# A change to a kernel

A Trainium2 kernel in raw Bass. Each change is traced through the code before it is run; then its result is given, and at the end why.

## The inputs

The reference program's inputs, by name, type and shape:

~~~text
x: float32 [50000, 128]
src: int32 [25000]
dst: int32 [25000]
edge_attr_16: float32 [25000, 16]
L0_gnn_W1: float32 [128, 256]
L0_gnn_b1: float32 [256]
L0_gnn_W2: float32 [256, 128]
L0_gnn_b2: float32 [128]
L1_gnn_w1l: float32 [128, 128]
L1_gnn_b1l: float32 [128]
L1_gnn_w1r: float32 [128, 128]
L1_gnn_w2l: float32 [128, 128]
L1_gnn_b2l: float32 [128]
L1_gnn_w2r: float32 [128, 128]
L2_gnn_lin_w: float32 [3, 128, 128]
L2_gnn_edge_w1: float32 [3, 16, 128]
L2_gnn_edge_b1: float32 [3, 128]
L2_gnn_edge_w2: float32 [3, 128, 128]
L2_gnn_edge_b2: float32 [3, 128]
L2_gnn_bias: float32 [3, 128]
L2_gnn_ln_w: float32 [3, 128]
L2_gnn_ln_b: float32 [3, 128]
L3_gnn_W_in: float32 [128, 128]
L3_gnn_a_src_in: float32 [2, 64]
L3_gnn_a_dst_in: float32 [2, 64]
L3_gnn_b_in: float32 [128]
L3_gnn_W_h: float32 [2, 128, 128]
L3_gnn_a_src_h: float32 [2, 2, 64]
L3_gnn_a_dst_h: float32 [2, 2, 64]
L3_gnn_b_h: float32 [2, 128]
L3_gnn_W_out: float32 [128, 128]
L3_gnn_a_src_out: float32 [2, 64]
L3_gnn_a_dst_out: float32 [2, 64]
L3_gnn_b_out: float32 [128]
~~~

## The kernel

This version passes the check below. Parts that the changes do not touch are left out, as marked.

~~~python
import concourse.bass as bass
from concourse import mybir
from contextlib import ExitStack
P = 128
N = 50000
E = 25000
D = 128
ED = 16
T = -(-E // P)
EP = T * P
QUADS = T // 4
QR = 4 * P
HALF = T // 2
NROW = EP + N
GW = D + 2
# ... lines 16 to 20 left out
KINDS = ["X", "C1", "C2", "S1", "S2", "LA", "LA", "LB", "GA", "GA", "GA", "GZ"]
class Steps:
    def __init__(self, sem, order, by=1, start=0, stages=KINDS, turns=QUADS):
        self.sem, self.order, self.by, self.start, self.stages, self.turns = sem, order, by, start, stages, turns
    def at(self, stage, turn, step=None):
        names = self.order.get(self.stages[stage], ())
        before = self.turns * sum(len(self.order.get(k, ())) for k in self.stages[:stage])
        k = 0 if step is None else names.index(step) + 1
        return turn * (self.by * len(names)) + (self.start + self.by * (before + k))
    def last(self, stage, turn, step):
        return self.at(stage, turn, step) - self.by * len(self.order[self.stages[stage]])
def gnn_program(nc, a, out):
    f32, i32 = mybir.dt.float32, mybir.dt.int32
    ALU, ACT, AX = mybir.AluOpType, mybir.ActivationFunctionType, mybir.AxisListType
    ds = bass.ds
    ctx = ExitStack()
    with ctx:
# ... lines 38 to 59 left out
        linw = sb("linw", [P, 3, D])
        ew1 = sb("ew1", [ED, 3, D])
# ... lines 62 to 66 left out
        WX = sb("WX", [P, 4, GW + 2])
        gb_c = sb("gb_c", [P, 4])
        b2_r, b2l_r, lnw_r, lnb_r, gout_r, c2_r = (
# ... lines 70 to 94 left out
        NV = sb("NV", [P, 4, T])
# ... lines 96 to 101 left out
        S = sb("S", [P, 4, P])
# ... lines 103 to 106 left out
        U = sb("U", [P, 4, D])
        GN = sb("GN", [P, 4, D])
        UT = sb("UT", [P, QR])
        OT = sb("OT", [P, QR])
        H1T = sb("H1T", [P, 2, QR])
        RO = sb("RO", [P, 4, GW])
# ... lines 113 to 115 left out
        sd, rs, nb = (sb(n, [P, 4]) for n in ("sd", "rs", "nb"))
# ... lines 117 to 119 left out
        eat = sb("eat", [ED, QR])
# ... lines 121 to 145 left out
        PS = ctx.enter_context(nc.psum_tensor("PS", [P, 8, 512], f32))
        def bank(b, w=D, k=4):
            return PS[:, b, 0:k * w].rearrange("p (j c) -> p j c", j=k)
        def pair(b, w=GW):
            return PS[:, b:b + 2, :].rearrange("p b (j c) -> p (b j) c", j=2)[:, :, 0:w]
        def wide(v, n):
            return v.unsqueeze(2).to_broadcast([v.shape[0], v.shape[1], n])
        def on4(v):
            return v.unsqueeze(1).to_broadcast([P, 4, D])
# ... lines 155 to 174 left out
        def psteps(name, order, by=1):
            return [Steps(sem(f"{name}{b}"), {"P": order}, by, 0, ["P"], PLAIN_TURNS) for b in (0, 1)]
# ... lines 177 to 183 left out
        q_st = {t: psteps(f"q_st{t}_", (t,), 16) for t in ("t1", "t2", "t3", "t4", "t8", "t9", "t10", "t11", "out")}
        AGG = ("C1", "C2", "S1", "S2", "LA", "LB", "GA", "GZ")
        four = ("t3", "t2", "t1", "t0")
        def steps(name, order, by=1, start=0):
            return Steps(sem(name), order, by, start)
        idxed = steps("idxed", {k: ("slots",) for k in KINDS})
        gat = [steps(f"gat{j}", {k: ("rows",) for k in KINDS}, 16) for j in range(4)]
# ... lines 191 to 197 left out
        eas = steps("eas", {k: ("attr",) for k in ("LA", "LB")}, 16)
        st_t = steps("st_t", {k: ("table",) for k in KINDS if k != "GZ"}, 16)
        st_x = steps("st_x", {k: ("rows",) for k in ("X", "C2", "S1", "S2", "LB")}, 16)
        st_o = [steps(f"st_o{j}", {"GZ": ("rows",)}, 16) for j in range(4)]
        vd = steps("vd", {
            "X": ("copy", "stats", "aggr", "rs", "nb"),
            "C1": ("own", "comb", "h1b"),
            "C2": ("own", "comb", "bias", "x", "stats", "aggr", "rs", "nb"),
            "S1": ("comb", "rB"),
            "S2": ("comb", "x", "stats", "aggr", "rs", "nb"),
            "LA": ("comb", "stats", "aggr", "rs", "nb"),
            "LB": ("comb", "stats", "aggr", "rs", "nb", "lnw", "lnb", "x", "stats2", "aggr2", "rs2", "nb2"),
            "GA": ("den", "comb", "dene", "rden", "norm"),
            "GZ": ("den", "comb", "dene", "rden", "norm", "bias", "x")})
        pd = steps("pd", {
            "C1": ("uT", "h1a", "h1b", "rows"), "S1": ("oT", "uT", "hT", "rA", "rB"), "S2": ("gT", "rows"),
# ... lines 214 to 222 stand in the diff
        m_p = Steps(sem("m_p"), {"mid": ("scan", "rowmax", "getmax", "rowown", "getown", "tile")}, 1, 0, ["mid"], 0)
        m_v = Steps(sem("m_v"), {"mid": ("es", "max", "maxes", "own", "owns", "power", "weights")}, 1, 0, ["mid"], 0)
        m_a = Steps(sem("m_a"), {"mid": ("exp",)}, 1, 0, ["mid"], 0)
        m_idx = sem("m_idx")
        ATTENTION = [s for s, k in enumerate(KINDS) if k in ("GA", "GZ")]
        OWN_SRC = {1: TAB[1], 2: TAB[2], 3: TAB[3], 4: SELF, 8: TAB[8], 9: TAB[9], 10: TAB[10], 11: TAB[11]}
        X_SRC = {2: XR[0], 4: XR[2], 7: XR[4], 11: XR[7]}
        X_DST = {0: XR[0], 2: XR[2], 3: SELF, 4: XR[4], 7: XR[7]}
        STAGES = list(enumerate(KINDS))
        LAST = QUADS - 1
        def quad_rows(t, Q):
            return t[ds(Q * QR, QR), :].rearrange("(j p) c -> p j c", p=P)
        def plain_rows(t, base):
            return t[ds(base, QR), :].rearrange("(p j) c -> p j c", j=4)
        def stage_stored(eng, s):
            for st in (st_t, st_x):
                if KINDS[s] in st.order:
                    eng.wait_ge(st.sem, st.at(s, LAST, st.order[KINDS[s]][-1]))
# ... lines 241 to 277 left out
        def attention_middle(dve, v, link, s):
# ... lines 279 to 283 left out
            dve.wait_ge(m_free.sem, m_free.at(s, LAST, "t0"))
            v.tensor_copy(ES[:, :, :], G[:, :, D:GW].rearrange("p t h -> p h t")).then_inc(m_v.sem, 1)
# ... lines 286 to 369 left out
        def _(sp):
# ... lines 371 to 383 left out
            with sp.Fori(0, LAST) as n:
                sp.wait_ge(e_tr, n)
                sp.dma_start(ea_in[:, :, :], ea[ds(n * QR, QR), :].rearrange("(p j) c -> p j c", j=4)).then_inc(e_ld, 16)
                alone(sp, (e_cp, n + 1))
                sp.dma_start(EAT[:, ds(n * QR, QR)], eat[:, :]).then_inc(e_st, 16)
            sp.dma_start(ea_last[0:(E - LAST * QR) // 4, :, :],
                         ea[LAST * QR:E, :].rearrange("(p j) c -> p j c", j=4)).then_inc(e_ld, 16)
            sp.wait_ge(e_cp, QUADS)
            sp.dma_start(EAT[:, LAST * QR:EP], eat[:, :]).then_inc(e_st, 16)
            sp.wait_ge(e_st, 16 * QUADS)
            def plain(m, bases):
# ... lines 395 to 397 left out
                def keep(name, tab, b, ready, rows, shift=EP):
# ... lines 399 to 401 left out
                    sp.dma_start(plain_rows(tab, bases[b] + shift), rows).then_inc(q_st[name][b].sem, 16)
                for b in (0, 1):
                    keep("t1", TAB[1], b, (q_a[b].sem, q_a[b].at(0, m, "g1")), PGN[b])
                for b in (0, 1):
                    keep("t2", TAB[2], b, (q_a[b].sem, q_a[b].at(0, m, "t1")), PRO[b][0][:, :, 0:D])
                for b in (0, 1):
                    keep("t3", TAB[3], b, (q_a[b].sem, q_a[b].at(0, m, "g2")), PGN[b])
                for b in (0, 1):
                    keep("t4", TAB[4], b, (q_a[b].sem, q_a[b].at(0, m, "rA")), PRO[b][1][:, :, 0:D])
# ... lines 411 to 421 left out
            for s, kind in STAGES:
                if s:
                    stage_stored(sp, s - 1)
                def quad(n):
                    return LAST - n if isinstance(n, int) else n * (-1) + LAST
                def load_attr(n):
                    alone(sp, (pd_e.sem, pd_e.at(s, n) if isinstance(n, int) and n == 0 else pd_e.last(s, n, "rT")))
                    sp.dma_start(eat[:, :], EAT[:, ds(quad(n) * QR, QR)]).then_inc(eas.sem, 16)
                def load(n):
                    first = isinstance(n, int) and n == 0
                    if kind in own.order:
                        used, step = {"C1": (vd, "own"), "C2": (vd, "own"), "S1": (pd, "oT")}.get(kind, (vd, "comb"))
                        sp.wait_ge(used.sem, used.at(s, n) if first else used.last(s, n, step))
                        w = GW if kind in hself.order else D
                        sp.dma_start(OWN[:, :, 0:w], quad_rows(OWN_SRC[s], quad(n))).then_inc(own.sem, 16)
# ... lines 437 to 480 stand in the diff
            g.memset(ident[:, :], 0.0).then_inc(c_pool, 1)
            g.iota(iota_row[:, :], [[1, P]], base=0, channel_multiplier=0,
                   allow_small_or_imprecise_dtypes=True).then_inc(c_pool, 1)
            g.memset(eps[:, :], LN_EPS).then_inc(c_pool, 1)
            g.memset(ones_row[:, :], 1.0).then_inc(c_pool, 1)
            pool.wait_ge(c_pool, 4)
            g.affine_select(out=ident[:, :], in_=ident[:, :], compare_op=ALU.not_equal, fill=1.0, base=0,
                            pattern=[[-1, P]], channel_multiplier=1).then_inc(c_pool, 1)
# ... lines 489 to 507 left out
            g.memset(GN[:, :, :], 0.0).then_inc(pd.sem, 4)
            pool.wait_ge(p_ready, 1)
            pool.wait_ge(p_fill, 16)
            with pool.Fori(0, QUADS) as n:
                for j in range(4):
                    pool.wait_ge(n_sc[j], n * 16)
                g.tensor_copy(idx_slot[:, 0:4], idx_dst[:, ds(n * 4, 4)]).then_inc(n_idx, 1)
                g.tensor_copy(node_slot[:, :, :], node_val[:, ds(n * 4, 4), :]).then_inc(n_val, 1)
# ... lines 516 to 522 left out
            with pool.Fori(0, QUADS) as n:
                g.tensor_copy(idx_slot[:, 0:4], idx_src[:, ds(n * 4, 4)]).then_inc(n_idx, 1)
# ... lines 525 to 530 left out
                g.tensor_copy(node_src[:, ds(n * 4, 4), :], node_slot[:, :, :]).then_inc(n_cp, 1)
                pool.wait_ge(n_cp, n + 1)
            def gather_quad(s, table, idx, w, n, half):
                Q4 = n * (-4) + 4 * LAST
# ... lines 535 to 538 left out
                g.tensor_copy(idx_slot[:, at:at + 4], idx[:, ds(Q4, 4)]).then_inc(idxed.sem, 1)
# ... lines 540 to 559 left out
            for s, kind in STAGES[1:]:
# ... lines 561 to 566 left out
                def messages(n):
                    Q4 = n * (-4) + 4 * LAST
# ... lines 569 to 571 left out
                    g.tensor_copy(G[:, ds(Q4, 4), D:GW],
                                  PT[:, 0:2, ds(Q4, 4)].rearrange("p h j -> p j h")).then_inc(mprod.sem, 1)
                def own_rows(n):
                    Q4 = n * (-4) + 4 * LAST
                    pool.wait_ge(own.sem, own.at(s, n, "rows"))
# ... lines 577 to 580 left out
                    if kind == "GZ":
                        for j in range(4):
                            pool.wait_ge(st_o[j].sem, st_o[j].at(s, n))
                        g.tensor_copy(idx_slot[:, 0:4], idx_dst[:, ds(Q4, 4)]).then_inc(m_idx, 1)
# ... lines 585 to 597 left out
        def _(dve):
# ... lines 599 to 700 left out
            def plain(m):
# ... lines 702 to 716 left out
                    dve.wait_ge(q_a[b].sem, q_a[b].at(0, m, "t1"))
# ... lines 718 to 735 left out
                for t, r, before in ((8, 0, "t2"), (9, 1, "t4"), (10, 0, "t8"), (11, 1, "t9")):
                    for b in (0, 1):
# ... lines 738 to 741 left out
                        v.tensor_copy(PRO[b][r], pair(4 * b + 2)).then_inc(q.sem, 1)
                for b in (0, 1):
                    q = q_v[b]
                    dve.wait_ge(q_a[b].sem, q_a[b].at(0, m, "g3"))
                    v.tensor_tensor(PXT[b], PXT[b], on4(gout_r[:, :]), ALU.add).then_inc(q.sem, 1)
# ... lines 747 to 762 left out
            v.tensor_scalar(te2[:, :], te2[:, :], -1.0, 1.0, ALU.mult, ALU.add).then_inc(p_va, 1)
# ... lines 764 to 770 left out
            def select(s, n, j):
                Q4 = n * (-4) + 4 * LAST
                weight = {"C": wgcn, "S": winv}.get(KINDS[s][0])
                dve.wait_ge(agg.sem, agg.last(s, n, f"t{0 if j == 3 else j}"))
                if j == 3:
                    v.tensor_tensor(LO[:, :, :], iota_row[0:1, :].unsqueeze(1).to_broadcast([1, 4, P]),
                                    wide(relL[:, ds(Q4, 4)], P), ALU.is_equal)
                if weight is None:
                    i = v.tensor_scalar(S[:, j, :], iota_row[:, :], rel[:, ds(Q4 + j, 1)], None, ALU.is_equal)
                else:
                    i = v.tensor_scalar(S[:, j, :], iota_row[:, :], rel[:, ds(Q4 + j, 1)], weight[:, ds(Q4 + j, 1)],
                                        ALU.is_equal, ALU.mult)
                i.then_inc(sel.sem, 1)
            def message(s, n, j):
                if j == 3:
                    dve.wait_ge(pd_e.sem, pd_e.at(s, n, "em"))
                dve.wait_ge(gat[j].sem, gat[j].at(s, n, "rows"))
                v.scalar_tensor_tensor(MP[:, j, 0:D], M[:, j, 0:D], wl2[:, ds(n * (-4) + (4 * LAST + j), 1)],
                                       bank(5)[:, j, :], ALU.mult, ALU.add).then_inc(mprod.sem, 1)
            def step(s, n, ins, name, *meanwhile):
                ins.then_inc(vd.sem, 1)
                for work in meanwhile:
                    work()
                alone(dve, (vd.sem, vd.at(s, n, name)))
# ... lines 795 to 803 left out
            def coef(s, n, k="", w1_=()):
                dve.wait_ge(ad.sem, ad.at(s, n, "sd" + k))
                step(s, n, v.reciprocal(rs[:, :], sd[:, :]), "rs" + k, *w1_)
                v.scalar_tensor_tensor(nb[:, :], mv[:, :, 0], -1.0, rs[:, :], ALU.mult, ALU.mult).then_inc(vd.sem, 1)
            def aggregated(s, n):
                dve.wait_ge(agg.sem, agg.at(s, n, "t0"))
                dve.wait_ge(carry.sem, carry.at(s, n, "t0"))
            A4ps = PS[:, 0:4, 0:D]
            def finish(s, kind, n, ahead):
                Q4 = n * (-4) + 4 * LAST
                s3, s2, s1, s0 = ahead
                if kind in ("C1", "C2"):
                    dve.wait_ge(own.sem, own.at(s, n, "rows"))
                    if kind == "C1":
                        dve.wait_ge(pd.sem, pd.last(s, n, "uT"))
                    else:
                        dve.wait_ge(st_x.sem, st_x.at(s, n))
                        dve.wait_ge(ad.sem, ad.at(s, n))
# ... lines 822 to 824 left out
                if kind == "C1":
                    v.tensor_tensor(U[:, :, :], A4ps, U[:, :, :], ALU.add).then_inc(vd.sem, 1)
                    for work in (s3, s2, s1, s0):
                        work()
                    dve.wait_ge(pd.sem, pd.at(s, n, "h1b"))
                    v.tensor_scalar(H1T[:, 1, :], PS[:, 6, :], b1[:, 1:2], 0.0, ALU.add, ALU.max).then_inc(vd.sem, 1)
                elif kind == "C2":
                    step(s, n, v.tensor_tensor(U[:, :, :], A4ps, U[:, :, :], ALU.add), "comb", s3)
                    step(s, n, v.tensor_tensor(U[:, :, :], U[:, :, :], on4(b2_r[:, :]), ALU.add), "bias", s2)
                    dve.wait_ge(xin.sem, xin.at(s, n, "rows"))
# ... lines 835 to 837 left out
                elif kind == "S1":
                    dve.wait_ge(pd.sem, pd.last(s, n, "uT"))
                    aggregated(s, n)
                    v.tensor_copy(U[:, :, :], A4ps).then_inc(vd.sem, 1)
                    for work in (s3, s2, s1, s0):
                        work()
                    dve.wait_ge(pd.sem, pd.at(s, n, "rB"))
                    dve.wait_ge(st_x.sem, st_x.at(s, n))
                    v.tensor_tensor(RB[:, :, :], bank(4), on4(b2l_r[:, :]), ALU.add).then_inc(vd.sem, 1)
                elif kind == "S2":
                    dve.wait_ge(own.sem, own.at(s, n, "rows"))
                    dve.wait_ge(st_x.sem, st_x.at(s, n))
                    dve.wait_ge(ad.sem, ad.last(s, n, "g"))
                    aggregated(s, n)
                    step(s, n, v.tensor_tensor(U[:, :, :], A4ps, OWN[:, :, 0:D], ALU.add), "comb", s3)
                    dve.wait_ge(xin.sem, xin.at(s, n, "rows"))
# ... lines 854 to 857 left out
                elif kind in ("LA", "LB"):
                    dve.wait_ge(ad.sem, ad.last(s, n, "n" if kind == "LA" else "g"))
# ... lines 860 to 865 left out
                else:
                    aggregated(s, n)
                    ps = PT[:, 2:4, ds(Q4, 4)].rearrange("p h j -> p j h")
                    v.tensor_tensor(den[:, :, :], PS[:, 0:4, D:GW], ps, ALU.add).then_inc(vd.sem, 1)
                    dve.wait_ge(hself.sem, hself.at(s, n, "own"))
                    if kind == "GA":
                        dve.wait_ge(pd.sem, pd.last(s, n, "uT"))
                    step(s, n, v.tensor_tensor(U[:, :, :], A4ps, OWN[:, :, 0:D], ALU.add), "comb", s3)
                    step(s, n, v.tensor_scalar_add(den[:, :, :], den[:, :, :], 1e-16), "dene", s2)
                    step(s, n, v.reciprocal(den[:, :, :], den[:, :, :]), "rden", s1)
                    for h in (0, 1):
                        uh = U[:, :, 64 * h:64 * h + 64]
                        i = v.tensor_tensor(uh, uh, wide(den[:, :, h], 64), ALU.mult)
                    if kind == "GA":
                        i.then_inc(vd.sem, 1)
                        s0()
                    else:
                        step(s, n, i, "norm", s0)
                        step(s, n, v.tensor_tensor(U[:, :, :], U[:, :, :], on4(gout_r[:, :]), ALU.add), "bias")
                        dve.wait_ge(xin.sem, xin.at(s, n, "rows"))
                        for j in range(4):
                            dve.wait_ge(st_o[j].sem, st_o[j].at(s, n))
# ... lines 888 to 894 stand in the diff
                sums(s, n, U, "2")
                coef(s, n, "2")
            for s, kind in STAGES:
                if kind == "X":
                    with dve.Fori(0, QUADS) as n:
                        for j in (3, 2, 1, 0):
                            dve.wait_ge(gat[j].sem, gat[j].at(s, n, "rows"))
                        dve.wait_ge(st_x.sem, st_x.at(s, n))
                        dve.wait_ge(ad.sem, ad.at(s, n))
                        step(s, n, v.tensor_copy(U[:, :, :], M[:, :, 0:D]), "copy")
                        sums(s, n, U)
                        coef(s, n)
                    continue
                if kind in hself.order:
                    with dve.Fori(0, QUADS) as n:
                        Q4 = n * (-4) + 4 * LAST
                        for j in (3, 2, 1, 0):
                            dve.wait_ge(gat[j].sem, gat[j].at(s, n, "rows"))
# ... lines 913 to 923 stand in the diff
                    select(s, 0, j)
                if kind in ("LA", "LB"):
                    for j in (3, 2, 1, 0):
                        message(s, 0, j)
                with dve.Fori(0, LAST) as n:
                    quad(n, True)
                quad(LAST, False)
        @block.tensor
        def _(pe):
            def turn(o, i):
                k = i.shape[0]
                return nc.tensor.transpose(o, i, ident[0:k, 0:k])
            def mm(o, l, r, start=True, stop=True):
                return nc.tensor.matmul(o, l, r, start=start, stop=stop)
# ... lines 938 to 964 left out
            pe.wait_ge(e_cp, LAST)
# ... lines 966 to 968 left out
            def turn4(o, rows):
                for j in range(4):
                    i = turn(o[:, P * j:P * j + P], rows[:, j, :])
                return i
            def rows4(o, hT, w):
                for j in range(4):
                    i = mm(o[:, j, :], hT[:, P * j:P * j + P], w)
                return i
            def plain(m):
                for b in (0, 1):
                    pe.wait_ge(q_v[b].sem, q_v[b].at(0, m))
                    pe.wait_ge(q_a[b].sem, q_a[b].at(0, m, "g1"))
                    turn4(PS[:, 4 * b], PGN[b]).then_inc(q_p[b].sem, 1)
                for b in (0, 1):
                    pe.wait_ge(q_a[b].sem, q_a[b].at(0, m, "gT1"))
                    mm(PS[:, 4 * b + 1], w1[:, 0:P], PTT[b]).then_inc(q_p[b].sem, 1)
                    mm(PS[:, 4 * b + 2], w1[:, P:2 * P], PTT[b]).then_inc(q_p[b].sem, 1)
# ... lines 986 to 992 left out
                for b in (0, 1):
                    pe.wait_ge(q_a[b].sem, q_a[b].at(0, m, "g2"))
                    turn4(PS[:, 4 * b], PGN[b]).then_inc(q_p[b].sem, 1)
                for b in (0, 1):
                    pe.wait_ge(q_a[b].sem, q_a[b].at(0, m, "gT2"))
                    mm(PS[:, 4 * b + 1], w1r[:, :], PTT[b]).then_inc(q_p[b].sem, 1)
                for b in (0, 1):
                    pe.wait_ge(q_a[b].sem, q_a[b].at(0, m, "h2"))
                    rows4(bank(4 * b + 2), PHT[b][:, 0, :], w2l[:, :]).then_inc(q_p[b].sem, 1)
                    rows4(bank(4 * b + 3), PHT[b][:, 0, :], w2r[:, :]).then_inc(q_p[b].sem, 1)
                for b in (0, 1):
                    pe.wait_ge(q_a[b].sem, q_a[b].at(0, m, "g3"))
                    turn4(PS[:, 4 * b], PGN[b]).then_inc(q_p[b].sem, 1)
                for l, hT, at in ((0, lambda b: PTT[b], "gT3"), (1, lambda b: PHT[b][:, 0, :], "h8"),
                                  (2, lambda b: PHT[b][:, 1, :], "h9"), (3, lambda b: PHT[b][:, 0, :], "h10")):
                    for b in (0, 1):
                        pe.wait_ge(q_a[b].sem, q_a[b].at(0, m, at))
                        if l < 3:
                            mm(PS[:, 4 * b + 1], WX[:, l, 0:D], hT(b)).then_inc(q_p[b].sem, 1)
                        if l:
                            pe.wait_ge(q_v[b].sem, q_v[b].at(0, m, f"r{7 + l}"))
                        rows4(pair(4 * b + 2), hT(b), WX[:, l, 0:GW]).then_inc(q_p[b].sem, 1)
            with pe.Fori(0, PLAIN_TURNS - 1) as m:
                plain(m)
# ... lines 1017 to 1026 stand in the diff
                for j in range(4):
                    i = mm(bank(5)[:, j, :], H1T[:, 0, P * j:P * j + P], ew2[:, l, :], False, j == 3)
                i.then_inc(pd_e.sem, 1)
            def tile(s, n, j):
                kind = KINDS[s]
                w = GW if kind in hself.order else D
                if j == 3:
                    if kind in hself.order:
                        pe.wait_ge(mprod.sem, mprod.at(s, n, "quad"))
                    pe.wait_ge(vd.sem, vd.last(s, n, "comb"))
                A = PS[:, j, 0:w]
                pe.wait_ge(sel.sem, sel.at(s, n, f"t{j}"))
                if kind in hself.order:
                    mm(A, S[:, j, :], G[:, ds(n * (-4) + (4 * LAST + j), 1), :].rearrange("p t c -> p (t c)"), True, False)
                elif kind in ("LA", "LB"):
                    pe.wait_ge(mprod.sem, mprod.at(s, n, f"t{j}"))
                    mm(A, S[:, j, :], MP[:, j, 0:D], True, False)
                else:
                    pe.wait_ge(gat[j].sem, gat[j].at(s, n, "rows"))
                    mm(A, S[:, j, :], M[:, j, 0:D], True, False).then_inc(m_free.sem, 1)
                pe.wait_ge(carry.sem, carry.at(s, n) + (3 - j))
                mm(A, LO[:, j, :], C[:, 0:w], False, True).then_inc(agg.sem, 1)
            def finish(s, kind, n, ahead):
                t3, t2, t1, t0 = ahead
# ... lines 1051 to 1054 left out
                if kind == "C1":
                    pe.wait_ge(vd.sem, vd.at(s, n, "comb"))
                    turn4(PS[:, 4], U).then_inc(pd.sem, 1)
                    t3()
                    pe.wait_ge(ad.sem, ad.at(s, n, "uT"))
                    mm(PS[:, 5, :], w1[:, 0:P], UT[:, :]).then_inc(pd.sem, 1)
                    mm(PS[:, 6, :], w1[:, P:2 * P], UT[:, :]).then_inc(pd.sem, 1)
                    t2()
                    pe.wait_ge(ad.sem, ad.at(s, n, "h1a"))
# ... lines 1064 to 1069 left out
                    i.then_inc(pd.sem, 1)
                    t0()
                elif kind == "C2":
                    for t in ahead:
                        t()
                elif kind == "S1":
                    pe.wait_ge(own.sem, own.at(s, n, "rows"))
                    turn4(PS[:, 5], OWN[:, :, 0:D]).then_inc(pd.sem, 1)
                    pe.wait_ge(vd.sem, vd.at(s, n, "comb"))
                    turn4(PS[:, 4], U).then_inc(pd.sem, 1)
                    t3()
                    pe.wait_ge(ad.sem, ad.at(s, n, "uT"))
                    mm(PS[:, 6, :], w1l[:, :], UT[:, :], True, False)
                    mm(PS[:, 6, :], w1r[:, :], OT[:, :], False, True).then_inc(pd.sem, 1)
                    t2()
                    pe.wait_ge(ad.sem, ad.at(s, n, "hT"))
                    rows4(bank(7), H1T[:, 0, :], w2l[:, :]).then_inc(pd.sem, 1)
# ... lines 1087 to 1099 stand in the diff
                    pe.wait_ge(ad.sem, ad.at(s, n, "n"))
                    turn4(PS[:, 6], GN).then_inc(pd.sem, 1)
                    t1()
                    pe.wait_ge(ad.sem, ad.at(s, n, "nT"))
# ... lines 1104 to 1116 stand in the diff
                    pe.wait_ge(vd.sem, vd.at(s, n, "norm"))
                    turn4(PS[:, 4], U).then_inc(pd.sem, 1)
                    t1()
                    pe.wait_ge(ad.sem, ad.at(s, n, "uT"))
                    half_rows(pair(6, GW + 2), OT[:, :], WX[:, s - 7, :], (0, 1))
# ... lines 1122 to 1148 stand in the diff
                return nc.scalar.activation(o, i, fn, **kw)
            nc.scalar.preload_act_table(ACT.Sqrt)
            act.wait_ge(c_pool, 5)
            with act.Fori(0, QUADS) as n:
                act.wait_ge(e_tr, n + 1)
                act.wait_ge(e_st, n * 16)
                f(eat[:, :].rearrange("c (p j) -> c j p", j=4),
                  PS[0:ED, 7, :].rearrange("c (j p) -> c j p", j=4), ACT.Copy).then_inc(e_cp, 1)
            act.wait_ge(p_va, 1)
            f(sd[:, 0:1], te4[:, 0:1], ACT.Sqrt, bias=eps[:, :]).then_inc(p_a, 1)
            act.wait_ge(c_load, LOADED)
            def norm(m, b, k, before):
                act.wait_ge(q_v[b].sem, q_v[b].at(0, m, f"aggr{k}"))
                f(PSD[b], PMV[b][:, :, 1], ACT.Sqrt, bias=eps[:, :]).then_inc(q_a[b].sem, 1)
            def apply(m, b, k, st):
                act.wait_ge(q_v[b].sem, q_v[b].at(0, m, f"nb{k}"))
# ... lines 1165 to 1168 left out
            def plain(m):
                for k in (1, 2, 3):
                    for b in (0, 1):
                        norm(m, b, k, None)
                    for b in (0, 1):
                        st = q_st["t1" if k == 2 else "t3"][b]
                        apply(m, b, k, (st.sem, st.at(0, m, st.order["P"][0]) if k > 1 else st.at(0, m)))
                    for b in (0, 1):
                        act.wait_ge(q_p[b].sem, q_p[b].at(0, m, f"gT{k}"))
                        f(PTT[b], PS[:, 4 * b, :], ACT.Copy).then_inc(q_a[b].sem, 1)
                    if k == 1:
                        for b in (0, 1):
                            act.wait_ge(q_p[b].sem, q_p[b].at(0, m, "h1a"))
                            f(PHT[b][:, 0, :], PS[:, 4 * b + 1, :], ACT.Relu, bias=b1[:, 0:1]).then_inc(q_a[b].sem, 1)
                        for b in (0, 1):
                            act.wait_ge(q_p[b].sem, q_p[b].at(0, m, "t1"))
                            st = q_st["t10"][b]
                            act.wait_ge(st.sem, st.at(0, m))
                            f(PRO[b][0][:, :, 0:D], bank(4 * b + 3), ACT.Copy).then_inc(q_a[b].sem, 1)
                    elif k == 2:
                        for b in (0, 1):
                            act.wait_ge(q_p[b].sem, q_p[b].at(0, m, "h2"))
                            f(PHT[b][:, 0, :], PS[:, 4 * b + 1, :], ACT.Relu, bias=b1l[:, 0:1]).then_inc(q_a[b].sem, 1)
                        for b in (0, 1):
                            act.wait_ge(q_p[b].sem, q_p[b].at(0, m, "rA"))
# ... lines 1194 to 1196 left out
                            f(PRO[b][1][:, :, 0:D], bank(4 * b + 2), ACT.Copy).then_inc(q_a[b].sem, 1)
                    else:
                        for l, name in ((0, "h8"), (1, "h9"), (2, "h10")):
                            for b in (0, 1):
                                act.wait_ge(q_p[b].sem, q_p[b].at(0, m, name))
                                f(PHT[b][:, l % 2, :], PS[:, 4 * b + 1, :], ACT.Relu,
                                  bias=gb_c[:, l:l + 1]).then_inc(q_a[b].sem, 1)
            with act.Fori(0, PLAIN_TURNS - 1) as m:
                plain(m)
            plain(PLAIN_TURNS - 1)
            act.wait_ge(p_va, 2)
            f(te3[:, :], te3[:, :], ACT.Sqrt)
            f(te4[:, :], te4[:, :], ACT.Sqrt).then_inc(p_a, 1)
# ... lines 1210 to 1219 stand in the diff
                f(H1T[:, 0, :], PS[:, 4, :], ACT.Relu, bias=eb1[:, s - 5:s - 4]).then_inc(ad_e.sem, 1)
            def carried(s, n, *tiles):
                w = GW if KINDS[s] in hself.order else D
                for j in tiles:
                    act.wait_ge(agg.sem, agg.at(s, n, f"t{j}"))
                    f(C[:, 0:w], PS[0:1, j, 0:w], ACT.Copy).then_inc(carry.sem, 1)
            def finish(s, kind, n, ahead):
                Q4 = n * (-4) + 4 * LAST
                def out_rows():
                    act.wait_ge(st_t.sem, st_t.at(s, n))
                    act.wait_ge(pd.sem, pd.at(s, n, "rA" if kind == "S1" else "rows"))
                    f(RO[:, :, 0:D], bank(7), ACT.Copy).then_inc(ad.sem, 1)
                if kind == "C2":
                    ahead(3, 2, 1, 0)
                    sqrts(s, n)
                    act.wait_ge(st_t.sem, st_t.at(s, n))
                    scaled(s, n, ACT.Relu)
                elif kind == "C1":
                    act.wait_ge(pd.sem, pd.at(s, n, "uT"))
                    f(UT[:, :], PS[:, 4, :], ACT.Copy).then_inc(ad.sem, 1)
                    ahead(3)
                    act.wait_ge(pd.sem, pd.at(s, n, "h1a"))
                    f(H1T[:, 0, :], PS[:, 5, :], ACT.Relu, bias=b1[:, 0:1]).then_inc(ad.sem, 1)
                    ahead(2, 1, 0)
                    out_rows()
                elif kind == "S1":
                    act.wait_ge(pd.sem, pd.at(s, n, "oT"))
                    f(OT[:, :], PS[:, 5, :], ACT.Copy).then_inc(ad.sem, 1)
                    act.wait_ge(pd.sem, pd.at(s, n, "uT"))
                    f(UT[:, :], PS[:, 4, :], ACT.Copy).then_inc(ad.sem, 1)
                    ahead(3)
                    act.wait_ge(pd.sem, pd.at(s, n, "hT"))
                    f(H1T[:, 0, :], PS[:, 6, :], ACT.Relu, bias=b1l[:, 0:1]).then_inc(ad.sem, 1)
                    ahead(2, 1, 0)
                    out_rows()
                elif kind == "S2":
# ... lines 1256 to 1282 stand in the diff
                    f(OT[:, :], PS[:, 4, :], ACT.Relu, bias=gb_c[:, s - 8:s - 7]).then_inc(ad.sem, 1)
# ... lines 1284 to 1295 stand in the diff
                        sqrts(s, n)
                        act.wait_ge(st_t.sem, st_t.at(s, n))
                        scaled(s, n, ACT.Relu)
# ... lines 1299 to 1314 stand in the diff
        "L2_gnn_bias", "L2_gnn_ln_w", "L2_gnn_ln_b", "L3_gnn_W_in", "L3_gnn_a_src_in", "L3_gnn_a_dst_in",
        "L3_gnn_b_in", "L3_gnn_W_h", "L3_gnn_a_src_h", "L3_gnn_a_dst_h", "L3_gnn_b_h", "L3_gnn_W_out",
        "L3_gnn_a_src_out", "L3_gnn_a_dst_out", "L3_gnn_b_out"]
def kernel(**inputs):
    import numpy as _np
    import concourse.bacc as _bacc
    from concourse.bass_utils import run_bass_kernel_spmd as _run
    nc = _bacc.Bacc("TRN2", target_bir_lowering=False, num_devices=1)
# ... lines 1323 to 1331 left out
~~~

## The check

Each version is built for the chip and then run in the instruction-level simulator with its race detector on. The run must end, and the outputs must be finite and agree with the reference within bounds. A version can fail by a data race, a semaphore race, a deadlock, NaN or inf, wrong values, a read of memory that it has not written, or a refusal by the build. The simulator fills memory that was never written with NaN and refuses most reads of bytes that still belong to an earlier tile.

## Change 1, to the kernel above

~~~diff
--- before.py
+++ after.py
@@ -214,9 +214,10 @@
             "LA": ("nT", "rows"), "LB": ("gT", "rows"), "GA": ("uT", "rows")}, 1, 4)
         ad = steps("ad", {
             "X": ("sd", "g"), "C1": ("uT", "h1a", "rows"), "C2": ("sd", "g"),
-            "S1": ("oT", "uT", "hT", "rA"), "S2": ("sd", "g", "gT", "rows"),
-            "LA": ("sd", "n", "nT", "rows"), "LB": ("sd", "n", "sd2", "g", "gT", "rows", "nv"),
+            "S1": ("oT", "uT", "hT", "rA"), "S2": ("sd", "g"),
+            "LA": ("sd", "n", "nT", "rows"), "LB": ("sd", "n", "sd2", "g"),
             "GA": ("uT", "rows", "nv")})
+        ad_t = steps("ad_t", {"S2": ("gT", "rows"), "LB": ("gT", "rows", "nv")})
         pd_e = steps("pd_e", {k: ("rT", "em") for k in ("LA", "LB")})
         ad_e = steps("ad_e", {k: ("rT",) for k in ("LA", "LB")})
         hself = steps("hself", {"GA": ("own",), "GZ": ("own",)})
@@ -437,44 +438,52 @@
                     if kind in xin.order:
                         sp.wait_ge(vd.sem, vd.at(s, n) if first else vd.last(s, n, "x"))
                         sp.dma_start(XIN[:, :, :], quad_rows(X_SRC[s], quad(n))).then_inc(xin.sem, 16)
-                def store(n):
+                def store_x(n):
                     xstep = {"X": "copy", "C2": "x", "S2": "x", "LB": "x"}.get(kind)
                     if xstep:
                         sp.wait_ge(vd.sem, vd.at(s, n, xstep))
                         sp.dma_start(quad_rows(X_DST[s], quad(n)), U[:, :, :]).then_inc(st_x.sem, 16)
+                def store(n):
                     astep, rows = {"X": ("g", GN[:, :, :]), "C2": ("g", GN[:, :, :]), "C1": ("rows", RO[:, :, 0:D]),
                                    "S1": ("rA", RO[:, :, 0:D]), "S2": ("rows", RO[:, :, 0:D]),
                                    "LA": ("rows", RO[:, :, 0:D]), "LB": ("rows", RO[:, :, :]),
                                    "GA": ("rows", RO[:, :, :])}[kind]
-                    sp.wait_ge(ad.sem, ad.at(s, n, astep))
+                    done = ad_t if kind in ad_t.order else ad
+                    sp.wait_ge(done.sem, done.at(s, n, astep))
                     sp.dma_start(quad_rows(TAB[s + 1], quad(n)), rows).then_inc(st_t.sem, 16)
                     if kind == "S1":
                         sp.wait_ge(vd.sem, vd.at(s, n, "rB"))
                         sp.dma_start(quad_rows(X_DST[s], quad(n)), RB[:, :, :]).then_inc(st_x.sem, 16)
                 if kind == "X":
                     with sp.Fori(0, QUADS) as n:
+                        store_x(n)
                         store(n)
                 elif kind == "GZ":
                     load(0)
                     with sp.Fori(0, LAST) as n:
                         load(n + 1)
-                elif kind in eas.order:
-                    load_attr(0)
-                    load_attr(1)
+                else:
+                    behind = kind in ad_t.order
+                    def turn(n):
+                        at = n if isinstance(n, int) else 1
+                        if kind in eas.order and at < LAST - 2:
+                            load_attr(n + 3)
+                        if at < LAST:
+                            load(n + 1)
+                        if behind and at:
+                            store(n - 1)
+                        store_x(n)
+                        if not behind or at == LAST:
+                            store(n)
+                    if kind in eas.order:
+                        for n in (0, 1, 2):
+                            load_attr(n)
                     load(0)
-                    with sp.Fori(0, LAST - 1) as n:
-                        load_attr(n + 2)
-                        load(n + 1)
-                        store(n)
-                    load(LAST)
-                    store(LAST - 1)
-                    store(LAST)
-                else:
-                    load(0)
-                    with sp.Fori(0, LAST) as n:
-                        load(n + 1)
-                        store(n)
-                    store(LAST)
+                    turn(0)
+                    with sp.Fori(1, LAST - 2) as n:
+                        turn(n)
+                    for n in (LAST - 2, LAST - 1, LAST):
+                        turn(n)
         @block.gpsimd
         def _(pool):
             g = nc.gpsimd
@@ -888,7 +897,7 @@
                         v.tensor_tensor(RO[:, :, 0:D], U[:, :, :], XIN[:, :, :], ALU.add).then_inc(vd.sem, 1)
             def finish_lb(s, n):
                 dve.wait_ge(ad.sem, ad.at(s, n, "n"))
-                step(s, n, v.tensor_tensor(U[:, :, :], GN[:, :, :], on4(lnw_r[:, :]), ALU.mult), "lnw")
+                step(s, n, v.tensor_tensor(U[:, :, :], U[:, :, :], on4(lnw_r[:, :]), ALU.mult), "lnw")
                 step(s, n, v.tensor_tensor(U[:, :, :], U[:, :, :], on4(lnb_r[:, :]), ALU.add), "lnb")
                 dve.wait_ge(xin.sem, xin.at(s, n, "rows"))
                 step(s, n, v.scalar_tensor_tensor(U[:, :, :], U[:, :, :], 0.0, XIN[:, :, :], ALU.max, ALU.add), "x")
@@ -913,11 +922,12 @@
                             v.tensor_copy(G[:, ds(Q4 + j, 1), :], M[:, j:j + 1, :]).then_inc(m_free.sem, 1)
                     attention_middle(dve, v, link, s)
                 def quad(n, more, s=s, kind=kind):
-                    finish(s, kind, n, [(lambda j=j: select(s, n + 1, j)) if more else (lambda: None)
-                                        for j in (3, 2, 1, 0)])
-                    if more and kind in ("LA", "LB"):
-                        for j in (3, 2, 1, 0):
-                            message(s, n + 1, j)
+                    def next_tile(j):
+                        if more:
+                            select(s, n + 1, j)
+                            if kind in ("LA", "LB"):
+                                message(s, n + 1, j)
+                    finish(s, kind, n, [lambda j=j: next_tile(j) for j in (3, 2, 1, 0)])
                     if kind == "LB":
                         finish_lb(s, n)
                 for j in (3, 2, 1, 0):
@@ -1017,10 +1027,11 @@
             plain(PLAIN_TURNS - 1)
             for b in (0, 1):
                 pe.wait_ge(q_v[b].sem, q_v[b].at(0, PLAIN_TURNS - 1, "xf"))
+            def edge_hidden(s, n):
+                pe.wait_ge(eas.sem, eas.at(s, n, "attr"))
+                mm(PS[:, 4, :], ew1[:, s - 5, :], eat[:, :]).then_inc(pd_e.sem, 1)
             def edge_terms(s, n):
                 l = s - 5
-                pe.wait_ge(eas.sem, eas.at(s, n, "attr"))
-                mm(PS[:, 4, :], ew1[:, l, :], eat[:, :]).then_inc(pd_e.sem, 1)
                 pe.wait_ge(ad_e.sem, ad_e.at(s, n, "rT"))
                 pe.wait_ge(mprod.sem, mprod.at(s, n))
                 mm(PS[:, 5, :], ones_row[:, :], eb2[0:1, l, :, :].rearrange("p j c -> p (j c)"), True, False)
@@ -1087,13 +1098,6 @@
                     t1()
                     rows4(bank(4), H1T[:, 0, :], w2r[:, :]).then_inc(pd.sem, 1)
                     t0()
-                elif kind == "S2":
-                    for t in ahead:
-                        t()
-                    pe.wait_ge(ad.sem, ad.at(s, n, "g"))
-                    turn4(PS[:, 4], GN).then_inc(pd.sem, 1)
-                    pe.wait_ge(ad.sem, ad.at(s, n, "gT"))
-                    rows4(bank(7), OT[:, :], linw[:, 0, :]).then_inc(pd.sem, 1)
                 elif kind == "LA":
                     t3()
                     t2()
@@ -1104,13 +1108,6 @@
                     half_rows(bank(7), OT[:, :], linw[:, s - 4, :], (0, 1))
                     t0()
                     half_rows(bank(7), OT[:, :], linw[:, s - 4, :], (2, 3)).then_inc(pd.sem, 1)
-                elif kind == "LB":
-                    for t in ahead:
-                        t()
-                    pe.wait_ge(ad.sem, ad.at(s, n, "g"))
-                    turn4(PS[:, 4], GN).then_inc(pd.sem, 1)
-                    pe.wait_ge(ad.sem, ad.at(s, n, "gT"))
-                    rows4(pair(6, GW + 2), OT[:, :], WX[:, 0, :]).then_inc(pd.sem, 1)
                 elif kind == "GA":
                     t3()
                     t2()
@@ -1122,27 +1119,62 @@
                     t0()
                     half_rows(pair(6, GW + 2), OT[:, :], WX[:, s - 7, :], (2, 3)).then_inc(pd.sem, 1)
                 else:
-                    for t in ahead:
-                        t()
+                    t3()
+                    t2()
+                    t1()
+                    t0()
+            def tail_turn(s, n):
+                pe.wait_ge(ad.sem, ad.at(s, n, "g"))
+                if KINDS[s] == "LB":
+                    pe.wait_ge(ad_t.sem, ad_t.at(s, n))
+                turn4(PS[:, 6 if KINDS[s] == "LB" else 4], GN).then_inc(pd.sem, 1)
+            def tail_rows(s, n):
+                pe.wait_ge(ad_t.sem, ad_t.at(s, n, "gT"))
+                if KINDS[s] == "S2":
+                    rows4(bank(7), OT[:, :], linw[:, 0, :]).then_inc(pd.sem, 1)
+                else:
+                    rows4(pair(6, GW + 2), OT[:, :], WX[:, 0, :]).then_inc(pd.sem, 1)
             for s, kind in STAGES:
                 if kind == "X":
                     continue
                 pe.wait_ge(vd.sem, vd.at(s, 0))
                 pe.wait_ge(ad.sem, ad.at(s, 0))
+                pe.wait_ge(ad_t.sem, ad_t.at(s, 0))
                 if kind in hself.order:
                     attention_turns(pe, turn, s)
-                def quad(n, more, s=s, kind=kind):
-                    if more and kind in ("LA", "LB"):
-                        edge_terms(s, n + 1)
-                    finish(s, kind, n, [(lambda j=j: tile(s, n + 1, j)) if more else (lambda: None)
-                                        for j in (3, 2, 1, 0)])
+                def quad(n, s=s, kind=kind):
+                    at = n if isinstance(n, int) else 1
+                    edge = kind in ("LA", "LB")
+                    def next_tile(j):
+                        if at < LAST:
+                            tile(s, n + 1, j)
+                            if j == 3 and edge and at < LAST - 1:
+                                edge_terms(s, n + 2)
+                            if j == 2 and kind in ad_t.order and at:
+                                tail_rows(s, n - 1)
+                    if edge and at < LAST - 1:
+                        edge_hidden(s, n + 2)
+                    if kind in ad_t.order and at:
+                        tail_turn(s, n - 1)
+                    finish(s, kind, n, [lambda j=j: next_tile(j) for j in (3, 2, 1, 0)])
+                    if kind in ad_t.order and at == LAST:
+                        tail_rows(s, n - 1)
+                        tail_turn(s, n)
+                        tail_rows(s, n)
                 if kind in ("LA", "LB"):
+                    edge_hidden(s, 0)
                     edge_terms(s, 0)
-                for j in (3, 2, 1, 0):
+                    edge_hidden(s, 1)
+                tile(s, 0, 3)
+                if kind in ("LA", "LB"):
+                    edge_terms(s, 1)
+                for j in (2, 1, 0):
                     tile(s, 0, j)
-                with pe.Fori(0, LAST) as n:
-                    quad(n, True)
-                quad(LAST, False)
+                quad(0)
+                with pe.Fori(1, LAST - 1) as n:
+                    quad(n)
+                quad(LAST - 1)
+                quad(LAST)
         @block.scalar
         def _(act):
             def f(o, i, fn, **kw):
@@ -1210,10 +1242,10 @@
             def sqrts(s, n, k=""):
                 act.wait_ge(vd.sem, vd.at(s, n, "aggr" + k))
                 f(sd[:, :], mv[:, :, 1], ACT.Sqrt, bias=eps[:, :]).then_inc(ad.sem, 1)
-            def scaled(s, n, fn, k=""):
+            def scaled(s, n, fn, k="", to=GN):
                 act.wait_ge(vd.sem, vd.at(s, n, "nb" + k))
                 for j in range(4):
-                    i = f(GN[:, j, :], U[:, j, :], fn, scale=rs[:, j:j + 1], bias=nb[:, j:j + 1])
+                    i = f(to[:, j, :], U[:, j, :], fn, scale=rs[:, j:j + 1], bias=nb[:, j:j + 1])
                 i.then_inc(ad.sem, 1)
             def edge_relu(s, n):
                 act.wait_ge(pd_e.sem, pd_e.at(s, n, "rT"))
@@ -1256,27 +1288,24 @@
                     ahead(3, 2, 1, 0)
                     sqrts(s, n)
                     scaled(s, n, ACT.Relu)
-                    act.wait_ge(pd.sem, pd.at(s, n, "gT"))
-                    f(OT[:, :], PS[:, 4, :], ACT.Copy).then_inc(ad.sem, 1)
-                    out_rows()
                 elif kind == "LA":
                     l = s - 5
+                    ahead(3)
                     sqrts(s, n)
+                    ahead(2)
                     scaled(s, n, ACT.Identity)
-                    ahead(3, 2)
                     act.wait_ge(pd.sem, pd.at(s, n, "nT"))
                     f(OT[:, :], PS[:, 6, :], ACT.Relu, scale=lnw_c[:, l:l + 1],
                       bias=lnb_c[:, l:l + 1]).then_inc(ad.sem, 1)
                     ahead(1, 0)
                     out_rows()
                 elif kind == "LB":
+                    ahead(3)
                     sqrts(s, n)
-                    scaled(s, n, ACT.Identity)
-                    ahead(3, 2, 1, 0)
+                    scaled(s, n, ACT.Identity, "", U)
+                    ahead(2, 1, 0)
                     sqrts(s, n, "2")
                     scaled(s, n, ACT.Relu, "2")
-                    act.wait_ge(pd.sem, pd.at(s, n, "gT"))
-                    f(OT[:, :], PS[:, 4, :], ACT.Copy).then_inc(ad.sem, 1)
                 elif kind == "GA":
                     ahead(3, 2)
                     act.wait_ge(pd.sem, pd.at(s, n, "uT"))
@@ -1284,12 +1313,25 @@
                     ahead(1, 0)
                 else:
                     ahead(3, 2, 1, 0)
-                if kind in ("LB", "GA"):
+                if kind == "GA":
+                    attention_rows(s, n, ad)
+            def attention_rows(s, n, done):
+                Q4 = n * (-4) + 4 * LAST
+                act.wait_ge(st_t.sem, st_t.at(s, n))
+                act.wait_ge(pd.sem, pd.at(s, n, "rows"))
+                f(RO[:, :, :], pair(6), ACT.Copy).then_inc(done.sem, 1)
+                f(NV[:, :, ds(Q4, 4)].rearrange("p k j -> p j k"), pair(6, GW + 2)[:, :, D:GW + 2],
+                  ACT.Copy).then_inc(done.sem, 1)
+            def tail_turned(s, n):
+                act.wait_ge(pd.sem, pd.at(s, n, "gT"))
+                f(OT[:, :], PS[:, 6 if KINDS[s] == "LB" else 4, :], ACT.Copy).then_inc(ad_t.sem, 1)
+            def tail_out(s, n):
+                if KINDS[s] == "S2":
                     act.wait_ge(st_t.sem, st_t.at(s, n))
                     act.wait_ge(pd.sem, pd.at(s, n, "rows"))
-                    f(RO[:, :, :], pair(6), ACT.Copy).then_inc(ad.sem, 1)
-                    f(NV[:, :, ds(Q4, 4)].rearrange("p k j -> p j k"), pair(6, GW + 2)[:, :, D:GW + 2],
-                      ACT.Copy).then_inc(ad.sem, 1)
+                    f(RO[:, :, 0:D], bank(7), ACT.Copy).then_inc(ad_t.sem, 1)
+                else:
+                    attention_rows(s, n, ad_t)
             for s, kind in STAGES:
                 if kind == "X":
                     with act.Fori(0, QUADS) as n:
@@ -1299,16 +1341,34 @@
                     continue
                 if kind in hself.order:
                     attention_exp(act, f, s)
-                def quad(n, more, s=s, kind=kind):
-                    if more and kind in ("LA", "LB"):
-                        edge_relu(s, n + 1)
-                    finish(s, kind, n, (lambda *tiles: carried(s, n + 1, *tiles)) if more else (lambda *tiles: None))
+                def quad(n, s=s, kind=kind):
+                    at = n if isinstance(n, int) else 1
+                    edge = kind in ("LA", "LB")
+                    behind = kind in ad_t.order
+                    def next_tiles(*tiles):
+                        for j in tiles:
+                            if at < LAST:
+                                carried(s, n + 1, j)
+                            if j == 2 and behind and 0 < at < LAST:
+                                tail_out(s, n - 1)
+                    if edge and at < LAST - 1:
+                        edge_relu(s, n + 2)
+                    if behind and at:
+                        tail_turned(s, n - 1)
+                    finish(s, kind, n, next_tiles)
+                    if behind and at == LAST:
+                        tail_out(s, n - 1)
+                        tail_turned(s, n)
+                        tail_out(s, n)
                 if kind in ("LA", "LB"):
                     edge_relu(s, 0)
+                    edge_relu(s, 1)
                 carried(s, 0, 3, 2, 1, 0)
-                with act.Fori(0, LAST) as n:
-                    quad(n, True)
-                quad(LAST, False)
+                quad(0)
+                with act.Fori(1, LAST - 1) as n:
+                    quad(n)
+                quad(LAST - 1)
+                quad(LAST)
 _INS = ["x", "src", "dst", "edge_attr_16", "L0_gnn_W1", "L0_gnn_b1", "L0_gnn_W2", "L0_gnn_b2",
         "L1_gnn_w1l", "L1_gnn_b1l", "L1_gnn_w1r", "L1_gnn_w2l", "L1_gnn_b2l", "L1_gnn_w2r",
         "L2_gnn_lin_w", "L2_gnn_edge_w1", "L2_gnn_edge_b1", "L2_gnn_edge_w2", "L2_gnn_edge_b2",
~~~

### Trace

1. Inventory, in diff order.
- Steps tables: `ad` loses S2 `gT, rows` and LB `gT, rows, nv`. The new `ad_t` takes them.
- SP: `store` is split into `store_x` and `store`. S2 and LB store the table one turn late. `load_attr` runs three quads ahead on the single `eat`.
- DVE: `lnw` reads U instead of GN. Each `message` follows its own `select`.
- PE: `edge_hidden` (bank 4) is split from `edge_terms` (bank 5). S2 and LB finishes move to `tail_turn` and `tail_rows`. LB's transpose moves from bank 4 to bank 6. An `ad_t` wait is added at stage start.
- ACT: `scaled` gains `to`, and LB's first one writes U. `ahead(3)` moves before `sqrts` in LA and LB. `tail_turned`, `tail_out` and `attention_rows` are new, and quad 0 is peeled.

2. Constants. T=196, QUADS=49, LAST=48. KINDS puts S2 at 4, LA at 5 and 6, LB at 7, GA at 8 to 10, GZ at 11. `ad_t.at(4,0)=0`, `ad_t.at(5,0)=98`, `ad_t.at(8,0)=98+147=245`. LB now has four `ad` steps: sd, n, sd2, g. ACT issues `sqrts`, `scaled`, `sqrts 2`, `scaled 2`, which is four. S2 has two of each. `ad.last(s,n,"g")` still subtracts one whole turn, so it means g of n-1.

3. Trip coverage. PE runs quad 0, the loop 1..46, then 47 and 48. `edge_hidden(n+2)` is issued for `at < 47`; quad 0 gives 2 and quad 46 gives 48, while 0 and 1 come from the prologue. `edge_terms` and `edge_relu` cover the same set. SP runs turn 0, 1..45, then 46, 47, 48. `load_attr(n+3)` for `at < 46` ends at 48 in turn 45. Table stores: turn 1 stores 0, turn 47 stores 46, turn 48 stores 47 and 48. `tail_rows` runs for 0..46 inside the tiles and for 47 and 48 at the end. Every index occurs once.

4. Can `eat` be overwritten while read? `load_attr(n+3)` waits `pd_e.last(s,n+3,"rT")`, which is rT of n+2. Relative values: load 1 waits 1, load 2 waits 3, load 3 waits 5. PE increments hidden0=1, terms0=2, hidden1=3, terms1=4, hidden2=5. Each load follows the completed matmul that read `eat`, and one `eas` DMA is in flight at a time.

5. Bank 4 and `H1T[:,0]` on the edge path. hidden(n+2) is queued behind terms(n+1), which waited `ad_e` rT(n+1), so ACT has read bank 4. edge_relu(n+2) overwrites H1T after rT(n+2), and TensorE matmuls complete in program order, so em(n+1) has already read H1T. Both are ordered.

6. Bank 5 and MP. terms(n+2) waits `mprod.at(s,n+2)`, meaning all four messages of n+1 have read bank 5. Message (n+1,3) waits em(n+1). The MP write follows `select`, whose `agg.last` waits are t0 of n for j=3 and then t2, t1, t0; tile n has consumed MP. The order 3,2,1,0 is unchanged.

7. Does moving terms(n+2) between tile 3 and tile 2 deadlock? It needs messages 3..0 of n+1. Some may sit in `coef`, behind `ad` sd(n). ACT reaches `sqrts(n)` after `carried(n+1,3)`, which needs only tile (n+1,3), already queued ahead of terms(n+2). That tile needs comb(n), select 3 and message 3. The LA/LB body is left out (860-865); every printed kind with a mid-turn ACT wait runs its first `work` on comb, before any sd wait. The unseen line is not decided further. ACT's `ahead(2)` in LA needs no value behind `n`, so no printed cycle appears.

8. Prologue. SP's `load_attr(2)` precedes `load(0)` and waits hidden1. PE reaches that through hidden0 and terms0, which need `eas` 0, ad_e 0 and old `mprod`. hidden1 needs load 1, which waits rT0. terms(1) follows tile (0,3) and needs messages of quad 0, issued by DVE without XIN. The prologue proceeds.

9. GN, OT and their readers. ACT writes GN for g(n) late in turn n. PE's tail_turn(n) reads it in turn n+1. ACT's turn n+1 begins with `tail_turned(n)`, which waits pd gT(n), before g(n+1). OT(n) is rewritten after `tail_out(n-1)` waited pd rows(n-1), so the matmul has read it. At turn 48, `tail_turned(47)` precedes the last g.

10. Banks 6 and 7 in LB. tail_turn(n) waits `ad_t.at(s,n)`, covering nv(n-1), so both reads of `pair(6)` are over. tail_rows(n) waits gT(n), so bank 6 has been copied out. In S2, tail_turn(n) overwrites bank 4 only after tail_rows(n-1) waited ad_t gT(n-1). Bank 7 is rewritten after gT(n), which ACT issues after rows(n-1). The PSUM page's bank × quadrant collision rule is therefore met by semaphores.

11. RO and `st_t`. `tail_out(n)` waits `st_t.at(s,n)`, stores 0..n-1. store(n-1) comes in SP turn n and waits ad_t rows(n-1), produced in ACT turn n, which itself waits store(n-2) from SP turn n-1. Before it SP waits x(n), which needs `xin(n)` from turn n-1 and, in LB, ACT's `n`, issued before tail_out. At the end, rows(48) waits store(47), and that needs only rows(47). There is no cycle, and two `st_t` DMAs never overlap.

12. U in LB. ACT's in-place write waits vd nb, after stats and comb; `finish_lb` waits ad n before lnw. The elementwise in-place activation has SBUF operands and fp32. comb(n+1) waits g(n). `store_x(n)` follows x(n), and U is not written again until that comb. Its `st_x` wait is in the left-out lines, and the diff does not alter it.

13. Stage boundaries. Does anything still learn of bank 7, OT or NV through `ad` alone? PE adds `ad_t.at(s,0)`: 98 before LA and 245 before GA, covering nv(48). ACT's own next writes of OT and NV come behind `pd` waits that PE signals after this `ad_t` wait. `stage_stored` covers rows(48) but not nv(48), so a Pool or DVE reader of NV relying on it and `ad` would race at stage 8. The printed DVE and Pool lines read G, PT, M and OWN, never NV. The `attention_*` bodies are left out.

14. Weighing. Apart from what the steps above leave to left-out lines, counts, trips, banks and buffers close on printed waits, and the arithmetic of LN and ReLU is unchanged. The riskiest access is LB's transpose into bank 6, closed by `pe.wait_ge(ad_t.sem, ad_t.at(s, n))`. Remaining doubt lies with unseen NV readers (B) and where the LA/LB body places its first work (D). The forecast is a pass.

Verdict before the run: it passes the check (chance of passing: 77 in 100).

### Result

The version passed the check.

## Why change 1 passed

A near version failed with a data race:

~~~text
PsumBankConflict: PSUM bank conflict (core 0): PE WRITE(PS) and the earlier Activation READ(PS) both use PSUM bank 4, partitions 0-31, and nothing orders them: the earlier instruction is Activation instruction #5660 and engine PE is only synchronized with Activation instructions through #5659.
Prior Instruction I-9368 : ACT Activation wait:S[pd_e]>=R[Activation_tmp_9365] out=[dt.float32@H1T_set:[[1024, 128], [1, 512]]] in=[dt.float32@PS_set+2048:[[4096, 128], [1, 512]], dt.float32@eb1_set+2:[[3, 128], [1, 1]], 1, 0] func=ActivationFunctionType.Relu  update:S[ad_e]++1
[cut]
~~~

From that version to this one:

~~~diff
--- before.py
+++ after.py
@@ -1126,5 +1126,7 @@
             def tail_turn(s, n):
                 pe.wait_ge(ad.sem, ad.at(s, n, "g"))
-                turn4(PS[:, 4], GN).then_inc(pd.sem, 1)
+                if KINDS[s] == "LB":
+                    pe.wait_ge(ad_t.sem, ad_t.at(s, n))
+                turn4(PS[:, 6 if KINDS[s] == "LB" else 4], GN).then_inc(pd.sem, 1)
             def tail_rows(s, n):
                 pe.wait_ge(ad_t.sem, ad_t.at(s, n, "gT"))
@@ -1323,5 +1325,5 @@
             def tail_turned(s, n):
                 act.wait_ge(pd.sem, pd.at(s, n, "gT"))
-                f(OT[:, :], PS[:, 4, :], ACT.Copy).then_inc(ad_t.sem, 1)
+                f(OT[:, :], PS[:, 6 if KINDS[s] == "LB" else 4, :], ACT.Copy).then_inc(ad_t.sem, 1)
             def tail_out(s, n):
                 if KINDS[s] == "S2":
~~~

In LB, PE issues `edge_hidden(s, n + 2)` into bank 4 and then, in the same quad, `tail_turn(s, n - 1)`. ACT's `edge_relu(s, n + 2)` reads bank 4. PE waits for that read only later, in `edge_terms`: `ad_e.at(s, n, "rT")`.

The near version transposed into `PS[:, 4]` for LB as well. The message names an ACT Relu reading bank 4, waiting on `pd_e` and incrementing `ad_e`. Its bias is `eb1_set+2`, the column that `eb1[:, s - 5:s - 4]` selects at s=7, which is LB. PE was synchronized only through ACT #5659, one short of that Relu, #5660. The PE instruction is not printed, but the count fits `tail_turn`'s transpose: it waits only for ACT's `g` of n-1, and in ACT's stream the next activation after that one is `edge_relu(s, n + 2)`.

Here LB uses bank 6. `attention_rows` reads `pair(6)` twice, the second time for NV. `pe.wait_ge(ad_t.sem, ad_t.at(s, n))` covers nv of n-1, so both reads are complete. `tail_rows` then waits for `gT` before it overwrites bank 6. S2 keeps bank 4, since it has no edge path. In LB, bank 4 is left to the edge path, where `edge_terms(n+1)` waits for rT(n+1) before `edge_hidden(n+2)` writes.

The deciding rule is the PSUM page's: two engines on one bank and quadrant must be ordered. The message agrees. Bank 6 without the added wait is not run.

On a chip. No chip run of this version is shown, and a pass in the simulator leaves that open.

The trace in hindsight. The forecast was right. Step 10 decided it, by ordering the bank 6 transpose after nv(n-1) and the bank 6 rows after the copy-out; step 5 ordered the edge path in bank 4. The trace did not spell out that a bank 4 tail would collide with `edge_relu`. One sentence of step 9 is false for LB: up to quad 46 ACT's turn begins with `edge_relu`, and `tail_turned` comes second. The order of `tail_turned` before the next `g` still holds, so the step's conclusion stands. Step 7 rested on the left-out LA/LB body, step 12 on a left-out `st_x` wait, and step 13 on the left-out `attention_*` bodies. The pass settles for the simulator that none of these doubts produced a deadlock or a reported race; it does not show the left-out lines.

To carry over. When work is deferred or hoisted across turns of a software pipeline, list for each PSUM bank the other engine's reads that are still pending at the new issue point. Check that the writer waits for the last of them before it writes, not later in the same turn.
